# Deeper software pipeline for the node phase, with separate residual buffers and split loads, and edge projections issued one pair ahead on the tensor engine

A Trainium2 kernel in raw Bass, reviewed for correctness before it was run.

## The reference

~~~python
import numpy as np
import jax
import jax.numpy as jnp
def _softmax(x, axis=-1):
    return jax.nn.softmax(x, axis=axis)
def _gelu(x):
    return jax.nn.gelu(x, approximate=True)
def _silu(x):
    return jax.nn.silu(x)
def _sigmoid(x):
    return jax.nn.sigmoid(x)
def _layernorm(x, axis=-1, eps=1e-05):
    m = jnp.mean(x, axis=axis, keepdims=True)
    v = jnp.var(x, axis=axis, keepdims=True)
    return (x - m) / jnp.sqrt(v + eps)
def _scatter_add(tgt, idx, src, axis=0):
    return tgt.at[idx].add(src)
def _segment_sum(src, seg, n):
    return jax.ops.segment_sum(src, seg, n)
kernel_name = 'mk_gnn_resnorm_d1_gnn_r8_0c3a28'
def setup_inputs(seed: int=0):
    np.random.seed(seed)
    _w = jnp.asarray
    def _rec_inputs():
        import jax
        import jax.numpy as jnp
        _gk = jax.random.key(seed)
        x = -0.000202 + 1 * jax.random.normal(jax.random.fold_in(_gk, 1), (12500, 128), jnp.float32)
        src = jax.random.randint(jax.random.fold_in(_gk, 2), (200000,), 0, 12500, jnp.int32)
        dst = jnp.minimum((12500 * jax.random.uniform(jax.random.fold_in(_gk, 3), (200000,)) ** 2.0).astype(jnp.int32), 99999)
        _o = jnp.argsort(dst, stable=True)
        src = src[_o]
        dst = dst[_o]
        edge_attr_128 = 7.68618e-05 + 1.00005 * jax.random.normal(jax.random.fold_in(_gk, 11), (200000, 128), jnp.float32)
        return (x, src, dst, edge_attr_128)
    x, src, dst, edge_attr_128 = _rec_inputs()
    def _L0_gnn_setup():
        import jax, jax.numpy as jnp
        import numpy as np
        HIDDEN = 128
        HEADS = 8
        HEAD_DIM = HIDDEN // HEADS
        N_NODES = 6250
        N_EDGES = 62500
        key = jax.random.key(seed)
        ks = jax.random.split(key, 12)
        s = 1.0 / np.sqrt(HIDDEN)
        inp = {'edge_state': jax.random.normal(ks[0], (N_NODES, HIDDEN), jnp.float32), 'lg_edge_index': jax.random.randint(ks[1], (2, N_EDGES), 0, N_NODES, jnp.int64), 'angle_emb': jax.random.normal(ks[2], (N_EDGES, HIDDEN), jnp.float32), 'Wq': jax.random.normal(ks[3], (HIDDEN, HIDDEN), jnp.float32) * s, 'bq': jnp.zeros((HIDDEN,), jnp.float32), 'Wk': jax.random.normal(ks[4], (HIDDEN, HIDDEN), jnp.float32) * s, 'bk': jnp.zeros((HIDDEN,), jnp.float32), 'Wv': jax.random.normal(ks[5], (HIDDEN, HIDDEN), jnp.float32) * s, 'bv': jnp.zeros((HIDDEN,), jnp.float32), 'We': jax.random.normal(ks[6], (HIDDEN, HIDDEN), jnp.float32) * s, 'Wskip': jax.random.normal(ks[7], (HIDDEN, HIDDEN), jnp.float32) * s, 'bskip': jnp.zeros((HIDDEN,), jnp.float32), 'Wbeta': jax.random.normal(ks[8], (3 * HIDDEN, 1), jnp.float32) * s, 'ln_gamma': jnp.ones((HIDDEN,), jnp.float32), 'ln_beta': jnp.zeros((HIDDEN,), jnp.float32)}
        return inp
    _L0_gnn_all = _L0_gnn_setup()
    _L0_gnn_in = {k: v for k, v in _L0_gnn_all.items() if k in ('Wq', 'bq', 'Wk', 'bk', 'Wv', 'bv', 'We', 'Wskip', 'bskip', 'Wbeta', 'ln_gamma', 'ln_beta')}
    del _L0_gnn_all
    return {'x': x, 'src': src, 'dst': dst, 'edge_attr_128': edge_attr_128, 'L0_gnn_Wq': _L0_gnn_in['Wq'], 'L0_gnn_bq': _L0_gnn_in['bq'], 'L0_gnn_Wk': _L0_gnn_in['Wk'], 'L0_gnn_bk': _L0_gnn_in['bk'], 'L0_gnn_Wv': _L0_gnn_in['Wv'], 'L0_gnn_bv': _L0_gnn_in['bv'], 'L0_gnn_We': _L0_gnn_in['We'], 'L0_gnn_Wskip': _L0_gnn_in['Wskip'], 'L0_gnn_bskip': _L0_gnn_in['bskip'], 'L0_gnn_Wbeta': _L0_gnn_in['Wbeta'], 'L0_gnn_ln_gamma': _L0_gnn_in['ln_gamma'], 'L0_gnn_ln_beta': _L0_gnn_in['ln_beta']}
def reference(x, src, dst, edge_attr_128, L0_gnn_Wq, L0_gnn_bq, L0_gnn_Wk, L0_gnn_bk, L0_gnn_Wv, L0_gnn_bv, L0_gnn_We, L0_gnn_Wskip, L0_gnn_bskip, L0_gnn_Wbeta, L0_gnn_ln_gamma, L0_gnn_ln_beta):
    import jax
    import jax.numpy as jnp
    def _L0_gnn_ref(edge_state, lg_edge_index, angle_emb, Wq, bq, Wk, bk, Wv, bv, We, Wskip, bskip, Wbeta, ln_gamma, ln_beta):
        import jax, jax.numpy as jnp
        import numpy as np
        HIDDEN = 128
        HEADS = 8
        HEAD_DIM = HIDDEN // HEADS
        N_NODES = 6250
        N_EDGES = 62500
        N = edge_state.shape[0]
        H, D = (HEADS, HEAD_DIM)
        src = lg_edge_index[0]
        dst = lg_edge_index[1]
        q = (edge_state @ Wq + bq).reshape(N, H, D)
        k = (edge_state @ Wk + bk).reshape(N, H, D)
        v = (edge_state @ Wv + bv).reshape(N, H, D)
        e = (angle_emb @ We).reshape(-1, H, D)
        k_e = k[src] + e
        v_e = v[src] + e
        alpha = jnp.einsum('ehd,ehd->eh', q[dst], k_e) / jnp.sqrt(jnp.float32(D))
        m = jax.ops.segment_max(alpha, dst, num_segments=N)
        a = jnp.exp(alpha - m[dst])
        z = jax.ops.segment_sum(a, dst, num_segments=N)
        attn = a / z[dst]
        out = jax.ops.segment_sum(attn[:, :, None] * v_e, dst, num_segments=N)
        out = out.reshape(N, H * D)
        x_r = edge_state @ Wskip + bskip
        beta = jax.nn.sigmoid(jnp.concatenate([out, x_r, out - x_r], axis=-1) @ Wbeta)
        out = beta * x_r + (1.0 - beta) * out
        mu = jnp.mean(out, axis=-1, keepdims=True)
        var = jnp.mean(jnp.square(out - mu), axis=-1, keepdims=True)
        out = (out - mu) / jnp.sqrt(var + 1e-05) * ln_gamma + ln_beta
        return edge_state + jax.nn.relu(out)
    edge_index = jnp.stack([src, dst])
    x = _layernorm(x + _L0_gnn_ref(x, edge_index, edge_attr_128, L0_gnn_Wq, L0_gnn_bq, L0_gnn_Wk, L0_gnn_bk, L0_gnn_Wv, L0_gnn_bv, L0_gnn_We, L0_gnn_Wskip, L0_gnn_bskip, L0_gnn_Wbeta, L0_gnn_ln_gamma, L0_gnn_ln_beta), axis=-1)
    return x
_drawn_inputs = setup_inputs
def setup_inputs(seed=0):
    import zlib
    import numpy as np
    out = dict(_drawn_inputs(seed))
    spreads = {'L0_gnn_bq': (0.0, 0.386),
     'L0_gnn_bk': (0.0, 0.8),
     'L0_gnn_bv': (0.0, 0.1),
     'L0_gnn_bskip': (0.0, 0.1),
     'L0_gnn_ln_gamma': (1.0, 0.2),
     'L0_gnn_ln_beta': (0.0, 0.1)}
    factors = {}
    for name, (base, spread) in spreads.items():
        noise = np.random.default_rng([zlib.crc32(name.encode()), seed]).standard_normal(out[name].shape)
        drawn = base * np.exp(spread * noise) if base else spread * noise
        out[name] = jnp.asarray(drawn.astype(out[name].dtype))
    for name, factor in factors.items():
        out[name] = (out[name] * factor).astype(out[name].dtype)
    return out
~~~

## The kernel before

This version passed the check below.

Parts that the change does not touch are left out, as marked.

~~~python
from contextlib import ExitStack
import concourse.bass as bass
from concourse import mybir
F32 = mybir.dt.float32
BF16 = mybir.dt.bfloat16
I32 = mybir.dt.int32
ALU = mybir.AluOpType
ACT = mybir.ActivationFunctionType
AX_X = mybir.AxisListType.X
RMAX = bass.bass_isa.ReduceOp.max
P = 128
H = 8
D = 16
C = H * D
N_NODES = 12500
N_EDGES = 200000
TILES_G = 4
EDGES_G = TILES_G * P
TILES_Q = 2 * TILES_G
PAIRS = 2 * -(-N_EDGES // (4 * EDGES_G))
GROUPS = 2 * PAIRS
TILES = GROUPS * TILES_G
EDGES = TILES * P
BLOCKS = 99
ROWS = BLOCKS * P
OUT_BLOCKS = 98
AC = C + H
PAIR = TILES_Q * P
EPS = 1e-5
RANGE = 60.0
BIG = 1e30
TB = 3
TSLOTS = 3
FB = 7
W_DMAS = 12
ZERO_DMAS = 11
ZERO_W = BLOCKS * AC // ZERO_DMAS
def build(nc, xT, x, eaT, srcT, dstT, dst, w, out):
    ctx = ExitStack()
    with ctx:
        def sb(name, shape, dt=F32):
            return ctx.enter_context(nc.sbuf_tensor(name, shape, dt))
        def ps(name, shape):
            return ctx.enter_context(nc.psum_tensor(name, shape, F32))
        def sem(name):
            return ctx.enter_context(nc.semaphore(name))
        kv_tab = nc.dram_tensor("kv_tab", (ROWS, 2 * C), F32).ap()
        q_tab = nc.dram_tensor("q_tab", (ROWS, C), F32).ap()
        sum_tab = nc.dram_tensor("sum_tab", (ROWS, AC), F32).ap()
        max_tab = nc.dram_tensor("max_tab", (ROWS, H), F32).ap()
        rel_row = nc.dram_tensor("rel_row", (1, EDGES), BF16).ap()
# ... lines 52 to 136 left out
        carve = [0]
        def part(*shape):
            size = 1
            for n in shape:
                size *= n
            view = logit[:, carve[0]:carve[0] + size]
            carve[0] += size
            if len(shape) == 1:
                return view
            names = ["a", "b", "c"][:len(shape)]
            return view.rearrange(f"p ({' '.join(names)}) -> p {' '.join(names)}", **dict(zip(names, shape)))
        n_sum = [part(FB, AC) for _ in range(2)]
        n_x = [part(FB, C) for _ in range(2)]
        n_xt = [part(FB * P) for _ in range(2)]
        n_att = [part(FB, C) for _ in range(2)]
        n_skip = [part(FB, C + 1) for _ in range(2)]
        n_junk = part(FB * C).rearrange("p (k c) -> p k c", k=FB)
        n_rz = sb("n_rz", [P, 2, FB, H])
        n_gate = sb("n_gate", [P, 2, 3, FB])
        n_bn = sb("n_bn", [P, 2, FB, 6])
        n_mv = sb("n_mv", [P, 2, 2, FB, 2])
        n_var = sb("n_var", [P, 2, 2, FB])
        n_inv = sb("n_inv", [P, 2, 2, FB])
        n_off = sb("n_off", [P, 2, 2, FB])
        power = sb("power", [P, FB])
        w_ld = sem("w_ld")
        ix_ld = sem("ix_ld")
# ... lines 164 to 205 left out
        logit_ok = sem("logit_ok")
        top_ok = sem("top_ok")
        negp_ok = sem("negp_ok")
        max_ok = sem("max_ok")
        hoten_ok = sem("hoten_ok")
        wv_ok = sem("wv_ok")
        shift_ok = sem("shift_ok")
        sums_st = sem("sums_st")
        n_ld = [sem(f"n_ld{p}") for p in range(2)]
        g_low_ok = sem("g_low_ok")
        g_init = sem("g_init")
        g_io = [sem(f"g_io{k}") for k in range(2)]
        g_ld = sem("g_ld")
        g_idx_ok = sem("g_idx_ok")
        g_get = [sem(f"g_get{k}") for k in range(4)]
        g_go = sem("g_go")
        g_pe = sem("g_pe")
        g_dve = sem("g_dve")
        g_act = sem("g_act")
        slot_free = sem("slot_free")
        store_free = sem("store_free")
        stats_in = sem("stats_in")
        n_mm = sem("n_mm")
        z_ok = sem("z_ok")
        rz_ok = sem("rz_ok")
        att_ok = sem("att_ok")
        skip_ok = sem("skip_ok")
        diff_ok = sem("diff_ok")
# ... lines 234 to 264 left out
        G_OWN, G_EXP, G_WV, G_DVE = 4, 18, 20, 23
        batches = OUT_BLOCKS // FB
        @block.sync
        def _(sp):
# ... lines 269 to 309 left out
            def window(g):
                return sp.value_load(dst_line[:, bass.ds(g * EDGES_G, 1)], min_val=0, max_val=N_NODES)
            def load(q, par, reuse):
                if reuse:
                    sp.wait_ge(e_ok, 2 * q - 2)
                    sp.wait_ge(row_ok, 2 * q - 2)
                    sp.wait_ge(q_ok, 2 * q - 2)
                sp.dma_start(ea[:, par, :], eaT[:, bass.ds(q * PAIR, PAIR)]).then_inc(ea_ld[par], 16)
                sp.dma_start(row[:, par, :], rel_row[:, bass.ds(q * PAIR, PAIR)]).then_inc(row_ld[par], 16)
                for u in range(2):
                    sp.dma_start(q_win[:, 2 * par + u, :], q_tab[bass.ds(window(2 * q + u), P), :]
                                 ).then_inc(qw_ld[par], 16)
            def store(q, par, ordered=(True, True)):
                for u in range(2):
                    g = 2 * q + u
# ... lines 325 to 327 left out
                    else:
# ... lines 329 to 331 left out
                        sp.sem_inc(store_free, 1)
                    sp.dma_start(sum_tab[bass.ds(w0, P), :], sums[:, 2 * par + u, :]).then_inc(sums_st, 16)
            with sp.If(grouped):
                load(0, 0, False)
# ... lines 336 to 342 left out
                with sp.Fori(3, loops) as i:
                    load(2 * i, 0, True)
                    store(2 * i - 4, 0)
                    load(2 * i + 1, 1, True)
                    store(2 * i - 3, 1)
                for q in range(PAIRS - 4, PAIRS):
                    store(q, q % 2)
                sp.wait_ge(sums_st, 16 * GROUPS)
            sp.wait_ge(wide_ok, 1)
            general = sp.value_load(wide[0:1, 0:1], min_val=0, max_val=1)
            with sp.If(general):
                for k in range(ZERO_DMAS):
                    sp.dma_start(sum_zero[:, k * ZERO_W:(k + 1) * ZERO_W], zeros[:, :]).then_inc(g_init, 16)
                sp.wait_ge(g_low_ok, 1)
                sp.dma_start(max_tab.rearrange("(p j) h -> p (j h)", p=P), g_low).then_inc(g_init, 16)
                def tile_load(t):
                    sp.dma_start(g_ea, eaT[:, bass.ds(t * P, P)]).then_inc(g_ld, 16)
                    sp.dma_start(g_dst, dst_line[:, bass.ds(t * P, P)].to_broadcast([P, P])).then_inc(g_ld, 16)
                tile_load(0)
                with sp.Fori(1, TILES) as t:
                    for k in range(2):
                        sp.wait_ge(g_io[k], 16 * t)
                    tile_load(t)
                sp.wait_ge(g_init, 16 * (ZERO_DMAS + 1))
                for k in range(2):
                    sp.wait_ge(g_io[k], 16 * TILES)
            def node_load(b, p):
                blocks = bass.ds(b * FB, FB)
                sp.dma_start(n_sum[p], sum_rows[:, blocks, :]).then_inc(n_ld[p], 16)
                sp.dma_start(n_x[p], x_rows[:, blocks, :]).then_inc(n_ld[p], 16)
                sp.dma_start(n_xt[p], xT[:, bass.ds(b * (FB * P), FB * P)]).then_inc(n_ld[p], 16)
            def node_store(b, p):
                sp.wait_ge(norm_ok[1], b + 1)
                sp.dma_start(out_rows[:, bass.ds(b * FB, FB), :], n_x[p]).then_inc(n_out[p], 16)
            node_load(0, 0)
            node_load(1, 1)
            with sp.Fori(0, batches // 2 - 1) as i:
                for p in range(2):
                    node_store(2 * i + p, p)
                    sp.wait_ge(n_out[p], 16 * (i + 1))
                    sp.sem_inc(store_free, 1)
                    node_load(2 * i + p + 2, p)
            node_store(batches - 2, 0)
            node_store(batches - 1, 1)
            for p in range(2):
                sp.wait_ge(n_out[p], 16 * (batches // 2))
        @block.gpsimd
        def _(pool):
            pool.memset(zeros[:, :], 0.0).then_inc(zeros_ok, 1)
            pool.iota(iota_pn[:, :], [[-1, P]], base=0, channel_multiplier=1,
                      allow_small_or_imprecise_dtypes=True).then_inc(iota_ok, 1)
# ... lines 394 to 402 left out
            for j in range(TSLOTS):
                pool.wait_ge(tab_st[j], 32 * tab_rounds)
            def gather(q, par, i, reuse):
                if reuse:
                    for u in range(2):
                        pool.wait_ge(kv_ld[2 * par + u], 16 * TILES_G * i)
                pool.tensor_copy(idx[:, par, :], src_all[:, bass.ds(q * TILES_Q, TILES_Q)]).then_inc(idx_ok, 1)
                pool.wait_ge(idx_ok, q + 1)
                if reuse:
# ... lines 412 to 433 left out
            with pool.If(general):
                def tile_rows(t):
                    pool.sem_inc(g_go, 1)
                    pool.tensor_copy(g_idx[:, 0:1], src_all[:, bass.ds(t, 1)]).then_inc(g_idx_ok, 1)
                    pool.tensor_copy(g_idx[:, 1:2], dst_all[:, bass.ds(t, 1)]).then_inc(g_idx_ok, 1)
                    pool.wait_ge(g_idx_ok, 2 * t + 2)
                    pool.sem_inc(g_go, 1)
# ... lines 441 to 446 left out
                    pool.wait_ge(g_dve, G_DVE * (t + 1))
                    pool.sem_inc(g_go, 1)
                    for k, (table, of) in enumerate(((sum_tab, g_new), (max_tab, g_max[:, :]))):
                        pool.indirect_dma_start(
                            out=table[:, :], out_offset=bass.IndirectOffsetOnAxis(ap=g_put[:, :], axis=0),
                            in_=of, in_offset=None, bounds_check=ROWS - 1, oob_is_err=False,
                        ).then_inc(g_io[k], 16)
                pool.wait_ge(g_init, 16 * (ZERO_DMAS + 1))
                tile_rows(0)
                with pool.Fori(1, TILES) as t:
                    for k in range(2):
                        pool.wait_ge(g_io[k], 16 * t)
                    tile_rows(t)
            pool.memset(power[:, :], -0.5).then_inc(power_ok, 1)
            pool.wait_ge(power_ok, 1)
            pool.wait_ge(w_ld, 16 * W_DMAS)
            def deviation(b, p, k):
                pool.wait_ge(mv_ok[k], b + 1)
                pool.sem_inc(power_ok, 1)
                pool.tensor_scalar(n_var[:, p, k, :], n_mv[:, p, k, :, 1], EPS, None, ALU.add).then_inc(var_ok[k], 1)
                pool.wait_ge(var_ok[k], b + 1)
                pool.tensor_tensor(n_inv[:, p, k, :], n_var[:, p, k, :], power[:, :], ALU.pow).then_inc(inv_ok[k], 1)
            def first_half(b, p):
                pool.wait_ge(skip_ok, b + 1)
                pool.wait_ge(att_ok, b + 1)
                pool.tensor_tensor(n_skip[p][:, :, 0:C], n_skip[p][:, :, 0:C], n_att[p], ALU.subtract
                                   ).then_inc(diff_ok, 1)
                deviation(b, p, 0)
            def second_half(b, p):
                pool.wait_ge(norm_ok[0], b + 1)
                pool.tensor_tensor(n_att[p], n_att[p], gamma[:, :].unsqueeze(1).to_broadcast([P, FB, C]), ALU.mult
                                   ).then_inc(gamma_ok, 1)
                deviation(b, p, 1)
            first_half(0, 0)
            with pool.Fori(0, batches // 2 - 1) as i:
                second_half(2 * i, 0)
                first_half(2 * i + 1, 1)
                second_half(2 * i + 1, 1)
                first_half(2 * i + 2, 0)
            second_half(batches - 2, 0)
            first_half(batches - 1, 1)
            second_half(batches - 1, 1)
        @block.tensor
        def _(pe):
            pe.wait_ge(setup, 2)
            pe.matmul(max_ps[:, 0:GROUPS], ones_f[:, :], first[:, :], start=True, stop=True).then_inc(first_mm, 1)
            pe.wait_ge(w_ok, 1)
            def table_step(i, j, reuse):
                pe.wait_ge(xt_ld[j], 16 * (i + 1))
                for b in range(TB):
                    if reuse:
                        pe.wait_ge(tab_ev, (i * TSLOTS + j - 1) * TB + b + 1)
                    pe.matmul(tab_banks[b][:, 0:3 * C], xt_buf[:, j, b * P:(b + 1) * P], w_kvq[:, :],
                              start=True, stop=True).then_inc(tab_mm, 1)
            for j in range(TSLOTS):
                table_step(0, j, j > 0)
            with pe.Fori(1, tab_rounds) as i:
                for j in range(TSLOTS):
                    table_step(i, j, True)
            pe.wait_ge(flag_ok, 1)
            grouped = pe.value_load(flag[0:1, 0:1], min_val=0, max_val=1)
            pe.wait_ge(tab_ev, BLOCKS)
            def spread_row(q, par, u, i, first_use=False):
                g = 2 * q + u
                if u == 0:
                    pe.wait_ge(row_ld[par], 16 * (i + 1))
                if not (first_use and par == 0 and u == 0):
                    pe.wait_ge(dist_ok, g)
                pe.matmul(row_ps[:, :], ones_b[:, :], row[:, par, u * EDGES_G:(u + 1) * EDGES_G],
                          start=True, stop=True).then_inc(row_ok, 1)
            def edge_part(q, par, u, i, first_use):
                g = 2 * q + u
                if u == 0:
                    pe.wait_ge(ea_ld[par], 16 * (i + 1))
                if not (first_use and par == 0):
                    pe.wait_ge(kve_ok, g - 1)
                for t in range(TILES_G):
                    mm = pe.matmul(e_ps[u][:, t * P:(t + 1) * P],
                                   ea[:, par, (u * TILES_G + t) * P:(u * TILES_G + t + 1) * P], we[:, :],
                                   start=True, stop=True)
                mm.then_inc(e_ok, 1)
            def q_spread(q, par, u, i, first_use):
                g = 2 * q + u
                if u == 0:
                    pe.wait_ge(qw_ld[par], 32 * (i + 1))
                pe.wait_ge(hotne_ok, g + 1)
                if not (first_use and par == 0):
                    pe.wait_ge(prod_ok, g - 1)
                for t in range(TILES_G):
# ... lines 536 to 538 left out
            def top_row(q, first_use=False):
                pe.wait_ge(top_ok, q + 1)
                if not first_use:
                    pe.wait_ge(negp_ok, q)
                pe.transpose(max_ps[0:1, 0:P], top[:, :], ident[:, :]).then_inc(topT_ok, 1)
            def max_spread(q, first_use=False):
                pe.wait_ge(max_ok, q + 2)
                if not first_use:
                    pe.wait_ge(negm_ok, q)
                pe.matmul(max_ps[:, 256:258], ones_f[:, :], neg_max[:, :], start=True, stop=True).then_inc(maxb_ok, 1)
            def node_sums(q, par, u, first_use=False):
# ... lines 550 to 552 left out
                pe.wait_ge(wv_ok, g + 1)
                if not first_use:
                    pe.wait_ge(sums_ok, g)
                for t in range(TILES_G):
                    pe.matmul(sum_ps[u][:, 0:AC], hot_en[:, s, t, :], wv[:, s, t, :], start=(t == 0), stop=False)
                pe.wait_ge(shift_ok, g + 1)
                pe.wait_ge(sums_ok, g + 1)
                pe.matmul(sum_ps[u][:, 0:AC], shift[:, u, :], sums[:, (s + 3) % 4, :],
                          start=False, stop=True).then_inc(sum_ok, 1)
            def step(q, par, i, first_use=False, last=False):
                before = not (first_use and par == 0)
                edge_part(q, par, 0, i, first_use)
                edge_part(q, par, 1, i, first_use)
                if before:
                    top_row(q - 1, first_use)
                    max_spread(q - 1, first_use)
                q_spread(q, par, 0, i, first_use)
                q_spread(q, par, 1, i, first_use)
                for u in range(2):
                    if not last:
                        spread_row(q + 1, 1 - par, u, i + par)
                    if before:
                        node_sums(q - 1, 1 - par, u, first_use)
            with pe.If(grouped):
                spread_row(0, 0, 0, 0, True)
                spread_row(0, 0, 1, 0, True)
                step(0, 0, 0, True)
                step(1, 1, 0, True)
                with pe.Fori(1, loops - 1) as i:
                    step(2 * i, 0, i)
                    step(2 * i + 1, 1, i)
                step(PAIRS - 2, 0, loops - 1)
                step(PAIRS - 1, 1, loops - 1, last=True)
                top_row(PAIRS - 1)
                max_spread(PAIRS - 1)
# ... lines 588 to 590 left out
            general = pe.value_load(wide[0:1, 0:1], min_val=0, max_val=1)
            with pe.If(general):
                with pe.Fori(0, TILES) as t:
                    pe.wait_ge(g_ld, 32 * t + 32)
                    pe.matmul(e_ps[0][:, 0:C], g_ea, we[:, :], start=True, stop=True).then_inc(g_pe, 1)
                    pe.wait_ge(g_dve, G_DVE * t + G_OWN)
                    for h in range(H):
                        mm = pe.matmul(q_ps[h // 4][:, (h % 4) * P:(h % 4 + 1) * P], g_own[:, h, :], ident[:, :],
                                       start=True, stop=True)
                    mm.then_inc(g_pe, 1)
                    pe.wait_ge(g_dve, G_DVE * t + G_WV)
                    pe.matmul(sum_ps[0][:, 0:AC], g_same, g_wv, start=True, stop=True).then_inc(g_pe, 1)
            pe.wait_ge(wskip_ok, 2)
            def skip_project(b, p, i, reuse):
                pe.wait_ge(n_ld[p], 48 * (i + 1))
                if reuse:
                    pe.wait_ge(skip_ok, b)
                for k in range(FB):
                    to = skip_banks[k // 3][:, (k % 3) * (C + 1):(k % 3 + 1) * (C + 1)]
                    pe.matmul(to, n_xt[p][:, k * P:(k + 1) * P], wskip[:, :], start=True, stop=False)
                    mm = pe.matmul(to, ones_f[:, :], skip_row[:, :], start=False, stop=True)
                mm.then_inc(n_mm, 1)
            skip_project(0, 0, 0, False)
            skip_project(1, 1, 0, True)
            with pe.Fori(1, batches // 2) as i:
                skip_project(2 * i, 0, i, True)
                skip_project(2 * i + 1, 1, i, True)
        @block.scalar
        def _(act):
# ... lines 620 to 622 left out
            act.wait_ge(setup, 7)
            def one_hot(q, par, u, reuse, first_use=False):
                g = 2 * q + u
                act.wait_ge(row_ok, g + 1)
                if not (first_use and par == 0):
                    act.wait_ge(hotne_ok, g - 1)
                act.activation(dist[:, u, :], row_ps[:, :], ACT.Abs, bias=neg_p[:, :]).then_inc(dist_ok, 1)
# ... lines 630 to 632 left out
                act.activation(hot_ne[:, 2 * par + u, :], dist[:, u, :], ACT.Relu, bias=1.0, scale=-1.0
                               ).then_inc(hotne_ok, 1)
            def edge_one_hot(q, par, u, reuse, first_use=False):
                g = 2 * q + u
                s = 2 * par + u
                if not (first_use and par == 0):
                    act.wait_ge(hoten_ok, g - 1)
                for t in range(TILES_G):
                    last = act.activation(dist_en[:, u, t, :], iota_n[:, :], ACT.Abs,
                                          bias=neg_rel[:, bass.ds(g * TILES_G + t, 1)])
                last.then_inc(disten_ok, 1)
                act.wait_ge(disten_ok, g + 1)
                if reuse:
# ... lines 646 to 671 left out
            reused = [False]
            def step(q, par, reuse=True, first_use=False, last=False):
                before = not (first_use and par == 0)
                if before:
# ... lines 676 to 685 left out
                edge_one_hot(q, par, 1, reuse, first_use)
            with act.If(grouped):
                one_hot(0, 0, 0, False, True)
                one_hot(0, 0, 1, False, True)
# ... lines 690 to 693 left out
                step(3, 1)
                with act.Fori(2, loops - 1) as i:
                    step(2 * i, 0)
                    step(2 * i + 1, 1)
                step(PAIRS - 2, 0)
                step(PAIRS - 1, 1, last=True)
                weights(PAIRS - 1, 1)
                sums_out(PAIRS - 1, 1, 0)
                sums_out(PAIRS - 1, 1, 1)
            act.wait_ge(wide_ok, 1)
            general = act.value_load(wide[0:1, 0:1], min_val=0, max_val=1)
            with act.If(general):
                with act.Fori(0, TILES) as t:
                    act.wait_ge(g_dve, G_DVE * t + G_EXP)
                    act.activation(g_exp[:, :, :], g_exp[:, :, :], ACT.Exp).then_inc(g_act, 1)
            def skip_out(b, p, i, reuse):
                act.wait_ge(n_mm, b + 1)
                if reuse:
                    act.wait_ge(mix_ok, b - 1)
                for k in range(0, FB, 3):
                    n = min(3, FB - k)
                    last = act.copy(n_skip[p][:, k:k + n, :],
                                    skip_banks[k // 3][:, 0:n * (C + 1)].rearrange("p (k c) -> p k c", c=C + 1))
                last.then_inc(skip_ok, 1)
                act.wait_ge(n_ld[p], 48 * (i + 1))
                act.mul(n_x[p], n_x[p], 2.0).then_inc(twice_ok, 1)
            def gate_exp(b, p):
                act.wait_ge(total_ok, b + 1)
                act.activation(n_gate[:, p, 2, :], n_gate[:, p, 1, :], ACT.Exp, scale=-1.0).then_inc(gexp_ok, 1)
            def norm(b, p, k, rows):
                act.wait_ge(off_ok[k], b + 1)
                for j in range(FB):
                    last = act.activation(rows[p][:, j, :], rows[p][:, j, :], ACT.Identity,
                                          bias=n_off[:, p, k, j:j + 1], scale=n_inv[:, p, k, j:j + 1])
                last.then_inc(norm_ok[k], 1)
            def node_step(b, p, i, reuse=True, before=True):
                skip_out(b, p, i, reuse)
                gate_exp(b, p)
                if before:
                    norm(b - 1, 1 - p, 1, n_x)
                norm(b, p, 0, n_att)
            node_step(0, 0, 0, False, False)
            node_step(1, 1, 0, False)
            with act.Fori(1, batches // 2) as i:
                node_step(2 * i, 0, i)
                node_step(2 * i + 1, 1, i)
            norm(batches - 1, 1, 1, n_x)
        @block.vector
        def _(dve):
            dve.memset(ones_f[:, :], 1.0)
            dve.memset(ones_b[:, :], 1.0)
            dve.memset(one_col[:, :], 1.0)
            dve.memset(neg_max[:, :], BIG).then_inc(max_ok, 1)
            dve.memset(sums[:, :, :], 0.0).then_inc(sums_ok, 1)
            dve.wait_ge(iota_ok, 2)
            dve.tensor_scalar(ident[:, :], iota_pn[:, :], 0.0, None, ALU.is_equal).then_inc(ident_ok, 1)
# ... lines 750 to 766 left out
            dve.wait_ge(setup, 7)
            dve.tensor_reduce(bad[:, 0:1], neg_rel[:, :], AX_X, ALU.max).then_inc(low_ok, 1)
            dve.tensor_reduce(bad[:, 1:2], neg_rel[:, :], AX_X, ALU.min, negate=True).then_inc(low_ok, 1)
            dve.tensor_reduce(bad[:, 2:3], delta[:, :], AX_X, ALU.min, negate=True).then_inc(low_ok, 1)
            dve.wait_ge(low_ok, 3)
            dve.tensor_scalar(bad[:, 1:2], bad[:, 1:2], float(1 - P), None, ALU.add).then_inc(setup, 1)
            dve.wait_ge(setup, 8)
            dve.tensor_reduce(bad[:, 3:4], bad[:, 0:3], AX_X, ALU.max).then_inc(setup, 1)
            dve.wait_ge(w_ld, 16 * W_DMAS)
            dve.tensor_tensor(w_out[:, :], wbeta[:, 0, :], wbeta[:, 2, :], ALU.add).then_inc(gate_ok, 1)
            dve.tensor_tensor(w_skip[:, :], wbeta[:, 1, :], wbeta[:, 2, :], ALU.subtract).then_inc(gate_ok, 1)
            dve.tensor_scalar(b_kvq[:, 2 * C:3 * C], b_kvq[:, 2 * C:3 * C], D ** -0.5, None, ALU.mult).then_inc(bq_ok, 1)
# ... lines 779 to 781 left out
            dve.wait_ge(bq_ok, 1)
            def table_step(i, j, reuse):
                if reuse:
                    dve.wait_ge(tab_st[j], 32 * i)
                for b in range(TB):
                    dve.wait_ge(tab_mm, (i * TSLOTS + j) * TB + b + 1)
                    dve.tensor_tensor(tab_buf[:, j, b, :], tab_banks[b][:, 0:3 * C], b_kvq[:, :],
                                      ALU.add).then_inc(tab_ev, 1)
            for j in range(TSLOTS):
                table_step(0, j, False)
# ... lines 792 to 795 left out
            grouped = dve.value_load(flag[0:1, 0:1], min_val=0, max_val=1)
            def keys_values(q, par, u, i, reuse):
                g = 2 * q + u
                s = 2 * par + u
# ... lines 800 to 804 left out
                dve.tensor_tensor(kve[:, s, :, :, :], kv[:, s, :, :].rearrange("p t (a c) -> p t a c", a=2),
                                  e4.to_broadcast([P, TILES_G, 2, C]), ALU.add).then_inc(kve_ok, 1)
            def products(q, par, u, first_use):
                g = 2 * q + u
# ... lines 809 to 816 left out
            def logits(q, par, u):
                g = 2 * q + u
                dve.wait_ge(prod_ok, g + 1)
                dve.tensor_reduce(logit[:, bass.ds(g * (TILES_G * H), TILES_G * H)],
                                  prod[:, u, :].rearrange("p (h d) -> p h d", d=D), AX_X, ALU.add).then_inc(logit_ok, 1)
            def pair_top(q, first_use=False):
                dve.wait_ge(logit_ok, 2 * q + 2)
                if not first_use:
                    dve.wait_ge(topT_ok, q)
                dve.tensor_reduce(top[:, :], logit[:, bass.ds(q * (TILES_Q * H), TILES_Q * H)], AX_X,
                                  ALU.max).then_inc(top_ok, 1)
            def pair_max(q, par, first_use=False):
                dve.wait_ge(topT_ok, q + 1)
                dve.tensor_reduce(neg_pair[:, :], max_ps[0:1, 0:P], AX_X, ALU.max, negate=True).then_inc(negp_ok, 1)
                dve.wait_ge(negp_ok, q + 1)
                dve.wait_ge(max_ok, q + 1)
                if not first_use:
                    dve.wait_ge(maxb_ok, q)
                dve.tensor_tensor(neg_max[:, par:par + 1], neg_max[:, 1 - par:2 - par], neg_pair[:, :],
                                  ALU.min).then_inc(max_ok, 1)
            def weighted(q, par, u, reuse):
                g = 2 * q + u
                s = 2 * par + u
# ... lines 840 to 871 left out
            with dve.If(grouped):
# ... lines 873 to 883 left out
                shifts(PAIRS - 1, 1, 1)
                dve.tensor_reduce(spread[:, 0:1], logit[:, :], AX_X, ALU.max).then_inc(wide_steps, 1)
                dve.tensor_reduce(spread[:, 1:2], logit[:, :], AX_X, ALU.min, negate=True).then_inc(wide_steps, 1)
            with dve.Else():
                dve.memset(spread[:, 0:2], BIG).then_inc(wide_steps, 2)
            dve.wait_ge(spread_ok, 1)
            dve.tensor_tensor(spread[:, 0:1], spread[:, 2:3], spread[:, 3:4], ALU.add).then_inc(wide_steps, 1)
            dve.wait_ge(wide_steps, 3)
            dve.tensor_scalar(wide[:, :], spread[:, 0:1], RANGE, 0.0, ALU.is_le, ALU.is_equal).then_inc(wide_ok, 1)
            dve.wait_ge(wide_ok, 1)
            general = dve.value_load(wide[0:1, 0:1], min_val=0, max_val=1)
            def general_tile(t):
# ... lines 896 to 938 left out
                dve.wait_ge(g_pe, 3 * t + 3)
                link(dve.tensor_tensor(g_new, sum_ps[0][:, 0:AC], g_old, ALU.add))
                assert done[0] == G_DVE
            with dve.If(general):
                dve.memset(g_low, -BIG).then_inc(g_low_ok, 1)
                with dve.Fori(0, TILES) as t:
                    general_tile(t)
            dve.wait_ge(gate_ok, 2)
            dve.tensor_tensor_reduce(skip_junk[:, :], wskip[:, 0:C], w_skip[:, :], 1.0, 0.0, ALU.mult, ALU.add,
                                     wskip[:, C:C + 1]).then_inc(wskip_ok, 1)
            dve.tensor_copy(skip_row[:, 0:C], bskip[0:1, :])
            dve.wait_ge(wskip_ok, 1)
            dve.tensor_tensor_reduce(skip_junk[0:1, :], bskip[0:1, :], w_skip[0:1, :], 1.0, 0.0, ALU.mult, ALU.add,
                                     skip_row[:, C:C + 1]).then_inc(wskip_ok, 1)
            def heads(ap):
                return ap.rearrange("p b (h d) -> p b h d", d=D)
            def attention(b, p, i):
                dve.wait_ge(n_ld[p], 48 * (i + 1))
                dve.tensor_scalar(n_rz[:, p, :, :], n_sum[p][:, :, C:AC], 1e-30, None, ALU.max).then_inc(z_ok, 1)
                dve.wait_ge(z_ok, b + 1)
                dve.reciprocal(n_rz[:, p, :, :], n_rz[:, p, :, :]).then_inc(rz_ok, 1)
                dve.wait_ge(rz_ok, b + 1)
                dve.tensor_tensor(heads(n_att[p]), heads(n_sum[p][:, :, 0:C]),
                                  n_rz[:, p, :, :].unsqueeze(3).to_broadcast([P, FB, H, D]), ALU.mult
                                  ).then_inc(att_ok, 1)
            def gate_score(b, p):
                dve.wait_ge(att_ok, b + 1)
                for k in range(FB):
                    last = dve.tensor_tensor_reduce(n_junk[:, k, :], n_att[p][:, k, :], w_out[:, :], 1.0, 0.0, ALU.mult,
                                                    ALU.add, n_gate[:, p, 0, k:k + 1])
                last.then_inc(score_ok, 1)
                dve.wait_ge(skip_ok, b + 1)
                dve.wait_ge(score_ok, b + 1)
                dve.tensor_tensor(n_gate[:, p, 1, :], n_gate[:, p, 0, :], n_skip[p][:, :, C], ALU.add
                                  ).then_inc(total_ok, 1)
            def mix(b, p):
                dve.wait_ge(gexp_ok, b + 1)
                dve.tensor_scalar(n_gate[:, p, 2, :], n_gate[:, p, 2, :], 1.0, None, ALU.add).then_inc(gden_ok, 1)
                dve.wait_ge(gden_ok, b + 1)
                dve.reciprocal(n_gate[:, p, 2, :], n_gate[:, p, 2, :]).then_inc(gate_done, 1)
                dve.wait_ge(diff_ok, b + 1)
                dve.wait_ge(gate_done, b + 1)
                for k in range(FB):
                    last = dve.scalar_tensor_tensor(n_att[p][:, k, :], n_skip[p][:, k, 0:C], n_gate[:, p, 2, k:k + 1],
                                                    n_att[p][:, k, :], ALU.mult, ALU.add)
                last.then_inc(mix_ok, 1)
                dve.wait_ge(mix_ok, b + 1)
                statistics(b, p, 0, n_att)
            def statistics(b, p, k, rows):
                for j in range(FB):
                    last = dve.bn_stats(n_bn[:, k, j, :], rows[p][:, j, :])
                last.then_inc(bn_ok[k], 1)
                dve.wait_ge(bn_ok[k], b + 1)
                dve.sem_inc(stats_in, 1)
                for j in range(FB):
                    last = dve.bn_aggr(n_mv[:, p, k, j, :], n_bn[:, k, j, :])
                last.then_inc(mv_ok[k], 1)
            def offsets(b, p, k):
                dve.wait_ge(mv_ok[k], b + 1)
                dve.wait_ge(inv_ok[k], b + 1)
                dve.scalar_tensor_tensor(n_off[:, p, k, :], n_mv[:, p, k, :, 0], -1.0, n_inv[:, p, k, :],
                                         ALU.mult, ALU.mult).then_inc(off_ok[k], 1)
            def residual(b, p):
                dve.wait_ge(gamma_ok, b + 1)
                dve.tensor_tensor(n_att[p], n_att[p], beta_ln[:, :].unsqueeze(1).to_broadcast([P, FB, C]), ALU.add
                                  ).then_inc(beta_ok, 1)
                dve.wait_ge(twice_ok, b + 1)
                dve.wait_ge(beta_ok, b + 1)
                dve.scalar_tensor_tensor(n_x[p], n_att[p], 0.0, n_x[p], ALU.max, ALU.add).then_inc(res_ok, 1)
                dve.wait_ge(res_ok, b + 1)
                statistics(b, p, 1, n_x)
            def node_step(b, p, i, before=True):
                attention(b, p, i)
                gate_score(b, p)
                if before:
                    residual(b - 1, 1 - p)
                mix(b, p)
                if before:
                    offsets(b - 1, 1 - p, 1)
                offsets(b, p, 0)
            node_step(0, 0, 0, False)
            node_step(1, 1, 0)
            with dve.Fori(1, batches // 2) as i:
                node_step(2 * i, 0, i)
                node_step(2 * i + 1, 1, i)
            residual(batches - 1, 1)
            offsets(batches - 1, 1, 1)
_WEIGHTS = ("Wq", "bq", "Wk", "bk", "Wv", "bv", "We", "Wskip", "bskip", "Wbeta", "ln_gamma", "ln_beta")
def kernel(**inputs):
    import numpy as np
    import concourse.bacc as bacc
    from concourse.bass_utils import run_bass_kernel_spmd
    x = np.zeros((ROWS, C), np.float32)
    x[:N_NODES] = inputs["x"]
    ea = np.zeros((C, EDGES), np.float32)
# ... lines 1034 to 1048 left out
    aps = {n: nc.dram_tensor(n, a.shape, mybir.dt.from_np(a.dtype), kind="ExternalInput").ap()
           for n, a in arrays.items()}
    out = nc.dram_tensor("out", (OUT_BLOCKS * P, C), F32, kind="ExternalOutput").ap()
# ... lines 1052 to 1056 left out
~~~

## The change

The node phase is re-pipelined so that the two normalisations of neighbouring batches overlap. The residual gets its own double buffer `n_res`, the loads of `x` are split from the loads of sums and transposed rows (`x_ld` beside `n_ld`), and each engine's node step is reordered so that batch b+1 starts while batches b-1 and b-2 finish. In the grouped edge phase the tensor engine now projects the edge attributes of pair q+1 during step q, so that the vector engine finds `e_ps` ready at the start of the next pair.

~~~diff
--- before.py
+++ after.py
@@ -146,8 +146,9 @@
             names = ["a", "b", "c"][:len(shape)]
             return view.rearrange(f"p ({' '.join(names)}) -> p {' '.join(names)}", **dict(zip(names, shape)))
         n_sum = [part(FB, AC) for _ in range(2)]
         n_x = [part(FB, C) for _ in range(2)]
+        n_res = [part(FB, C) for _ in range(2)]
         n_xt = [part(FB * P) for _ in range(2)]
         n_att = [part(FB, C) for _ in range(2)]
         n_skip = [part(FB, C + 1) for _ in range(2)]
         n_junk = part(FB * C).rearrange("p (k c) -> p k c", k=FB)
@@ -211,8 +212,9 @@
         wv_ok = sem("wv_ok")
         shift_ok = sem("shift_ok")
         sums_st = sem("sums_st")
         n_ld = [sem(f"n_ld{p}") for p in range(2)]
+        x_ld = [sem(f"x_ld{p}") for p in range(2)]
         g_low_ok = sem("g_low_ok")
         g_init = sem("g_init")
         g_io = [sem(f"g_io{k}") for k in range(2)]
         g_ld = sem("g_ld")
@@ -365,24 +367,43 @@
                     tile_load(t)
                 sp.wait_ge(g_init, 16 * (ZERO_DMAS + 1))
                 for k in range(2):
                     sp.wait_ge(g_io[k], 16 * TILES)
-            def node_load(b, p):
+            def load_sums(b, p):
                 blocks = bass.ds(b * FB, FB)
                 sp.dma_start(n_sum[p], sum_rows[:, blocks, :]).then_inc(n_ld[p], 16)
-                sp.dma_start(n_x[p], x_rows[:, blocks, :]).then_inc(n_ld[p], 16)
                 sp.dma_start(n_xt[p], xT[:, bass.ds(b * (FB * P), FB * P)]).then_inc(n_ld[p], 16)
+            def load_x(b, p):
+                sp.dma_start(n_x[p], x_rows[:, bass.ds(b * FB, FB), :]).then_inc(x_ld[p], 16)
             def node_store(b, p):
                 sp.wait_ge(norm_ok[1], b + 1)
-                sp.dma_start(out_rows[:, bass.ds(b * FB, FB), :], n_x[p]).then_inc(n_out[p], 16)
-            node_load(0, 0)
-            node_load(1, 1)
-            with sp.Fori(0, batches // 2 - 1) as i:
-                for p in range(2):
-                    node_store(2 * i + p, p)
-                    sp.wait_ge(n_out[p], 16 * (i + 1))
-                    sp.sem_inc(store_free, 1)
-                    node_load(2 * i + p + 2, p)
+                sp.dma_start(out_rows[:, bass.ds(b * FB, FB), :], n_res[p]).then_inc(n_out[p], 16)
+            def node_step(b, p, store=True, x=True, sums_too=True):
+                if store:
+                    node_store(b - 2, p)
+                if x:
+                    sp.wait_ge(res_ok, b)
+                    load_x(b + 1, 1 - p)
+                if sums_too:
+                    sp.wait_ge(att_ok, b + 2)
+                    sp.wait_ge(n_mm, b + 2)
+                    load_sums(b + 3, 1 - p)
+            load_sums(0, 0)
+            load_sums(1, 1)
+            load_x(0, 0)
+            load_x(1, 1)
+            sp.wait_ge(att_ok, 1)
+            sp.wait_ge(n_mm, 1)
+            load_sums(2, 0)
+            node_step(0, 0, store=False, x=False)
+            node_step(1, 1, store=False)
+            with sp.Fori(1, batches // 2 - 2) as i:
+                node_step(2 * i, 0)
+                node_step(2 * i + 1, 1)
+            node_step(batches - 4, 0)
+            node_step(batches - 3, 1, sums_too=False)
+            node_step(batches - 2, 0, sums_too=False)
+            node_step(batches - 1, 1, x=False, sums_too=False)
             node_store(batches - 2, 0)
             node_store(batches - 1, 1)
             for p in range(2):
                 sp.wait_ge(n_out[p], 16 * (batches // 2))
@@ -465,28 +486,35 @@
                 pool.sem_inc(power_ok, 1)
                 pool.tensor_scalar(n_var[:, p, k, :], n_mv[:, p, k, :, 1], EPS, None, ALU.add).then_inc(var_ok[k], 1)
                 pool.wait_ge(var_ok[k], b + 1)
                 pool.tensor_tensor(n_inv[:, p, k, :], n_var[:, p, k, :], power[:, :], ALU.pow).then_inc(inv_ok[k], 1)
-            def first_half(b, p):
+            def difference(b, p):
                 pool.wait_ge(skip_ok, b + 1)
                 pool.wait_ge(att_ok, b + 1)
                 pool.tensor_tensor(n_skip[p][:, :, 0:C], n_skip[p][:, :, 0:C], n_att[p], ALU.subtract
                                    ).then_inc(diff_ok, 1)
-                deviation(b, p, 0)
-            def second_half(b, p):
+            def scale(b, p):
                 pool.wait_ge(norm_ok[0], b + 1)
                 pool.tensor_tensor(n_att[p], n_att[p], gamma[:, :].unsqueeze(1).to_broadcast([P, FB, C]), ALU.mult
                                    ).then_inc(gamma_ok, 1)
-                deviation(b, p, 1)
-            first_half(0, 0)
-            with pool.Fori(0, batches // 2 - 1) as i:
-                second_half(2 * i, 0)
-                first_half(2 * i + 1, 1)
-                second_half(2 * i + 1, 1)
-                first_half(2 * i + 2, 0)
-            second_half(batches - 2, 0)
-            first_half(batches - 1, 1)
-            second_half(batches - 1, 1)
+            def node_step(b, p, before=True, after=True):
+                if before:
+                    scale(b - 1, 1 - p)
+                deviation(b, p, 0)
+                if after:
+                    difference(b + 1, 1 - p)
+                if before:
+                    deviation(b - 1, 1 - p, 1)
+            difference(0, 0)
+            node_step(0, 0, before=False)
+            node_step(1, 1)
+            with pool.Fori(1, batches // 2 - 1) as i:
+                node_step(2 * i, 0)
+                node_step(2 * i + 1, 1)
+            node_step(batches - 2, 0)
+            node_step(batches - 1, 1, after=False)
+            scale(batches - 1, 1)
+            deviation(batches - 1, 1, 1)
         @block.tensor
         def _(pe):
             pe.wait_ge(setup, 2)
             pe.matmul(max_ps[:, 0:GROUPS], ones_f[:, :], first[:, :], start=True, stop=True).then_inc(first_mm, 1)
@@ -517,9 +545,9 @@
             def edge_part(q, par, u, i, first_use):
                 g = 2 * q + u
                 if u == 0:
                     pe.wait_ge(ea_ld[par], 16 * (i + 1))
-                if not (first_use and par == 0):
+                if not first_use:
                     pe.wait_ge(kve_ok, g - 1)
                 for t in range(TILES_G):
                     mm = pe.matmul(e_ps[u][:, t * P:(t + 1) * P],
                                    ea[:, par, (u * TILES_G + t) * P:(u * TILES_G + t + 1) * P], we[:, :],
@@ -560,10 +588,8 @@
                 pe.matmul(sum_ps[u][:, 0:AC], shift[:, u, :], sums[:, (s + 3) % 4, :],
                           start=False, stop=True).then_inc(sum_ok, 1)
             def step(q, par, i, first_use=False, last=False):
                 before = not (first_use and par == 0)
-                edge_part(q, par, 0, i, first_use)
-                edge_part(q, par, 1, i, first_use)
                 if before:
                     top_row(q - 1, first_use)
                     max_spread(q - 1, first_use)
                 q_spread(q, par, 0, i, first_use)
@@ -572,11 +598,14 @@
                     if not last:
                         spread_row(q + 1, 1 - par, u, i + par)
                     if before:
                         node_sums(q - 1, 1 - par, u, first_use)
+                    if not last:
+                        edge_part(q + 1, 1 - par, u, i + par, first_use and par == 0)
             with pe.If(grouped):
-                spread_row(0, 0, 0, 0, True)
-                spread_row(0, 0, 1, 0, True)
+                for u in range(2):
+                    spread_row(0, 0, u, 0, True)
+                    edge_part(0, 0, u, 0, True)
                 step(0, 0, 0, True)
                 step(1, 1, 0, True)
                 with pe.Fori(1, loops - 1) as i:
                     step(2 * i, 0, i)
@@ -601,9 +630,9 @@
                     pe.wait_ge(g_dve, G_DVE * t + G_WV)
                     pe.matmul(sum_ps[0][:, 0:AC], g_same, g_wv, start=True, stop=True).then_inc(g_pe, 1)
             pe.wait_ge(wskip_ok, 2)
             def skip_project(b, p, i, reuse):
-                pe.wait_ge(n_ld[p], 48 * (i + 1))
+                pe.wait_ge(n_ld[p], 32 * (i + 1))
                 if reuse:
                     pe.wait_ge(skip_ok, b)
                 for k in range(FB):
                     to = skip_banks[k // 3][:, (k % 3) * (C + 1):(k % 3 + 1) * (C + 1)]
@@ -705,40 +734,48 @@
             with act.If(general):
                 with act.Fori(0, TILES) as t:
                     act.wait_ge(g_dve, G_DVE * t + G_EXP)
                     act.activation(g_exp[:, :, :], g_exp[:, :, :], ACT.Exp).then_inc(g_act, 1)
-            def skip_out(b, p, i, reuse):
+            def skip_out(b, p, reuse=True):
                 act.wait_ge(n_mm, b + 1)
                 if reuse:
                     act.wait_ge(mix_ok, b - 1)
                 for k in range(0, FB, 3):
                     n = min(3, FB - k)
                     last = act.copy(n_skip[p][:, k:k + n, :],
                                     skip_banks[k // 3][:, 0:n * (C + 1)].rearrange("p (k c) -> p k c", c=C + 1))
                 last.then_inc(skip_ok, 1)
-                act.wait_ge(n_ld[p], 48 * (i + 1))
-                act.mul(n_x[p], n_x[p], 2.0).then_inc(twice_ok, 1)
             def gate_exp(b, p):
                 act.wait_ge(total_ok, b + 1)
                 act.activation(n_gate[:, p, 2, :], n_gate[:, p, 1, :], ACT.Exp, scale=-1.0).then_inc(gexp_ok, 1)
+            def twice_x(p, i):
+                act.wait_ge(x_ld[p], 16 * (i + 1))
+                act.mul(n_x[p], n_x[p], 2.0).then_inc(twice_ok, 1)
             def norm(b, p, k, rows):
                 act.wait_ge(off_ok[k], b + 1)
                 for j in range(FB):
                     last = act.activation(rows[p][:, j, :], rows[p][:, j, :], ACT.Identity,
                                           bias=n_off[:, p, k, j:j + 1], scale=n_inv[:, p, k, j:j + 1])
                 last.then_inc(norm_ok[k], 1)
-            def node_step(b, p, i, reuse=True, before=True):
-                skip_out(b, p, i, reuse)
-                gate_exp(b, p)
+            def node_step(b, p, i, before=True, reuse=True, after=True):
                 if before:
-                    norm(b - 1, 1 - p, 1, n_x)
+                    norm(b - 2, p, 1, n_res)
+                if after:
+                    skip_out(b + 1, 1 - p, reuse)
+                    gate_exp(b + 1, 1 - p)
                 norm(b, p, 0, n_att)
-            node_step(0, 0, 0, False, False)
-            node_step(1, 1, 0, False)
-            with act.Fori(1, batches // 2) as i:
+                twice_x(p, i)
+            skip_out(0, 0, False)
+            gate_exp(0, 0)
+            node_step(0, 0, 0, before=False, reuse=False)
+            node_step(1, 1, 0, before=False)
+            with act.Fori(1, batches // 2 - 1) as i:
                 node_step(2 * i, 0, i)
                 node_step(2 * i + 1, 1, i)
-            norm(batches - 1, 1, 1, n_x)
+            node_step(batches - 2, 0, batches // 2 - 1)
+            node_step(batches - 1, 1, batches // 2 - 1, after=False)
+            norm(batches - 2, 0, 1, n_res)
+            norm(batches - 1, 1, 1, n_res)
         @block.vector
         def _(dve):
             dve.memset(ones_f[:, :], 1.0)
             dve.memset(ones_b[:, :], 1.0)
@@ -952,9 +989,9 @@
                                      skip_row[:, C:C + 1]).then_inc(wskip_ok, 1)
             def heads(ap):
                 return ap.rearrange("p b (h d) -> p b h d", d=D)
             def attention(b, p, i):
-                dve.wait_ge(n_ld[p], 48 * (i + 1))
+                dve.wait_ge(n_ld[p], 32 * (i + 1))
                 dve.tensor_scalar(n_rz[:, p, :, :], n_sum[p][:, :, C:AC], 1e-30, None, ALU.max).then_inc(z_ok, 1)
                 dve.wait_ge(z_ok, b + 1)
                 dve.reciprocal(n_rz[:, p, :, :], n_rz[:, p, :, :]).then_inc(rz_ok, 1)
                 dve.wait_ge(rz_ok, b + 1)
@@ -997,32 +1034,47 @@
                 dve.wait_ge(mv_ok[k], b + 1)
                 dve.wait_ge(inv_ok[k], b + 1)
                 dve.scalar_tensor_tensor(n_off[:, p, k, :], n_mv[:, p, k, :, 0], -1.0, n_inv[:, p, k, :],
                                          ALU.mult, ALU.mult).then_inc(off_ok[k], 1)
-            def residual(b, p):
+            def residual(b, p, reuse, i):
                 dve.wait_ge(gamma_ok, b + 1)
                 dve.tensor_tensor(n_att[p], n_att[p], beta_ln[:, :].unsqueeze(1).to_broadcast([P, FB, C]), ALU.add
                                   ).then_inc(beta_ok, 1)
                 dve.wait_ge(twice_ok, b + 1)
                 dve.wait_ge(beta_ok, b + 1)
-                dve.scalar_tensor_tensor(n_x[p], n_att[p], 0.0, n_x[p], ALU.max, ALU.add).then_inc(res_ok, 1)
+                if reuse:
+                    dve.wait_ge(n_out[p], 16 * i)
+                dve.scalar_tensor_tensor(n_res[p], n_att[p], 0.0, n_x[p], ALU.max, ALU.add).then_inc(res_ok, 1)
+            def second_statistics(b, p):
                 dve.wait_ge(res_ok, b + 1)
-                statistics(b, p, 1, n_x)
-            def node_step(b, p, i, before=True):
-                attention(b, p, i)
-                gate_score(b, p)
+                statistics(b, p, 1, n_res)
+            def node_step(b, p, i, reuse=True, before=2, after=True):
+                mix(b, p)
+                if before == 2:
+                    offsets(b - 2, p, 1)
                 if before:
-                    residual(b - 1, 1 - p)
-                mix(b, p)
+                    residual(b - 1, 1 - p, reuse, i + p - 1)
+                if after:
+                    attention(b + 1, 1 - p, i + p)
+                offsets(b, p, 0)
+                if after:
+                    gate_score(b + 1, 1 - p)
                 if before:
-                    offsets(b - 1, 1 - p, 1)
-                offsets(b, p, 0)
-            node_step(0, 0, 0, False)
-            node_step(1, 1, 0)
-            with dve.Fori(1, batches // 2) as i:
+                    second_statistics(b - 1, 1 - p)
+            attention(0, 0, 0)
+            gate_score(0, 0)
+            node_step(0, 0, 0, before=0)
+            node_step(1, 1, 0, reuse=False, before=1)
+            node_step(2, 0, 1, reuse=False)
+            node_step(3, 1, 1)
+            with dve.Fori(2, batches // 2 - 1) as i:
                 node_step(2 * i, 0, i)
                 node_step(2 * i + 1, 1, i)
-            residual(batches - 1, 1)
+            node_step(batches - 2, 0, batches // 2 - 1)
+            node_step(batches - 1, 1, batches // 2 - 1, after=False)
+            offsets(batches - 2, 0, 1)
+            residual(batches - 1, 1, True, batches // 2 - 1)
+            second_statistics(batches - 1, 1)
             offsets(batches - 1, 1, 1)
 _WEIGHTS = ("Wq", "bq", "Wk", "bk", "Wv", "bv", "We", "Wskip", "bskip", "Wbeta", "ln_gamma", "ln_beta")
 def kernel(**inputs):
     import numpy as np
~~~

## The check

The check is the build for the chip, then a run in the instruction-level simulator with its race detector on. The run must end, and the outputs must be finite and agree with the reference within bounds. The ways it can end:

A. it passes
B. a data race: two accesses to the same memory (SBUF, PSUM or DRAM) that nothing orders, a PSUM bank conflict among them
C. a semaphore race: a wait that different increments can meet, or an increment or clear that is not ordered with a wait and can change what the wait sees
D. deadlock or hang: instructions wait on each other for ever, whether the build finds the cycle, the simulator stops, or the run times out
E. NaN or inf turns up in an output or on the way
F. wrong values: finite, but they differ from the reference by more than the check allows
G. a read of memory that was never written or still holds another tile's data, or an access out of bounds
H. the build refuses the kernel: no space, an operand or instruction that the hardware rules do not allow, or a check of the builder such as low-precision accumulation
I. the chip stops the program with an error

## The review, before the run

Constants: `batches` is 14, PAIRS 196, GROUPS 392.

**Space.** `logit` must hold TILES*H = 12544 floats per partition. The carve is now 1904 + 4*1792 + 1806 + 896 = 11774, so `n_res` fits.

**Node loads.**
- `load_sums` covers batches 0..13 and `load_x` covers 0..13, once each.
- `n_ld[p]` gains 32 per batch, and both waiters use `32 * (i + 1)`.
- Batch b+2 loads only after `att_ok` and `n_mm` reach b+1, so the vector and tensor engines have both passed their `n_ld` waits. No later increment can satisfy an earlier wait.
- `n_x[p]` is reloaded after `res_ok` for its last reader, and that residual waited on `twice_ok`.

**`n_res`.** The residual of batch 2i waits for `n_out[0] >= 16*i`, and batch 2i+1 waits for `n_out[1] >= 16*i`. That is exactly the earlier stores of the slot. Batches 0 and 1 skip the wait correctly.

**Small tiles.**
- `n_inv[p,1]` is rewritten after `scale(b)` has seen `norm_ok[0]`. On the scalar engine that comes after `norm(b-2, p, 1, n_res)`.
- `n_off`, `n_mv`, `n_gate`, `n_skip` and the shared `n_bn[k]` are each ordered by a wait between last read and next write.
- `n_att[p]` is rewritten by `attention(b+1)` after `residual(b-1)`, behind the `rz_ok` wait.

**Deadlock in the node phase.** Walking step b gives no cycle: mix(b) needs the exp and difference from step b-1, offsets(b-2) feeds norm(b-2), and residual(b-1) needs the store of b-3 from sync step b-1. The tail closes: residual(13) needs six stores on slot 1, the last being batch 11.

**Edge phase, least trusted.** `edge_part` writes `e_ps[u]`, indexed by u alone, so group g overwrites group g-2. The guard is `pe.wait_ge(kve_ok, g - 1)`: `keys_values` of group g-2 must have read the bank.

- Before, the guard was skipped under `first_use and par == 0`, with `par` the pair's own parity. Only pair 0 skipped it. Pair 1 was called with `first_use` true but par 1, and it waited.
- Now the guard is `if not first_use`, and the call is `edge_part(q + 1, 1 - par, u, i + par, first_use and par == 0)`. Here `par` is the parity of step q, not of pair q+1.
- In `step(0, 0, 0, True)` the argument is True while the pair projected is 1. Groups 2 and 3 skip `kve_ok >= 1` and `kve_ok >= 2`.
- The prologue has already filled `e_ps[0]` and `e_ps[1]` with groups 0 and 1, so this is the second use of both banks.

Another path might order them. Before group 2 the tensor engine waits on `qw_ld[0]`, `hotne_ok` up to 2, `row_ld[1]`, `dist_ok >= 2` and `ea_ld[1]`. These come from sync DMAs and the scalar engine's one-hots, not from `keys_values`. `q_spread` skips `prod_ok` in this step, and `top_row`, `max_spread` and `node_sums` do not run because `before` is false.

Nothing therefore orders the matmul into `e_ps[0]` after the vector engine's `kve` add for group 0. That add also needs the gathered `kv` rows, so it may well run late. The same holds for `e_ps[1]`. The Trainium skill's PSUM page says concurrent access by two engines to one bank and quadrant is a collision, not arbitrated. Even without overlap in time, group 0 could be added to group 2's projection.

From `step(1, 1, 0, True)` onward the argument is False and the guard returns. Restoring the wait for pair 1 would not deadlock, since `keys_values(0)` needs only `e_ok` and gathers already independent of it.

With the race detector on, the unordered write and read should be reported before any output is compared.

A 5%, B 87%, C 1%, D 2%, E 0.5%, F 3%, G 0.5%, H 0.5%, I 0.5%

Forecast: B

## The result

The version failed with a data race.

~~~text
PsumBankConflict: PSUM bank conflict (core 0): PE WRITE(e_ps0) and the earlier DVE READ(e_ps0) both use PSUM bank 0, partitions 0-31, and nothing orders them: the earlier instruction is DVE instruction #124 and engine PE is only synchronized with DVE instructions through #123. Two engines may not access one 2048-byte PSUM bank within the same 32-partition quadrant at the same time, reads included and whether or not their bytes overlap (here partitions 0-127 on DVE and 0-127 on PE): the bank is one single-ported RAM per partition and the hardware does not arbitrate. On trn2 the NEFF runs to completion and NRT reports TRAINIUM_NC_ERROR_TYPE_PSUM_COLLISION (NRT_EXEC_COMPLETED_WITH_ERR, code 1004), a colliding read can return corrupted data and a colliding Activation or DVE write is mostly dropped; measured for every pairing of a PE write, an Activation read or write and a DVE read or write in one block, clean across quadrants and across banks. Order the two with a semaphore wait, or put them on different banks. (neuron-cc's scheduler fences such pairs, in a pass concourse does not run; Tile serializes the accesses to each PSUM bank.)
Prior Instruction I-2955 : DVE TensorTensor wait:S[e_ok]>=1 out=[dt.float32@kve_set:[[4096, 128], [1, 1024]]] in=[dt.float32@kv_set:[[4096, 128], [1, 1024]], dt.float32@e_ps0_set:[[512, 128], [128, 4], [0, 2], [1, 128]]] op=AluOpType.add  update:S[kve_ok]++1
Current Instruction I-1637 :  PE Matmult wait:S[ea_ld1]>=16 out=[dt.float32@e_ps0_set:[[512, 128], [1, 128]]] in=[dt.float32@we_set:[[128, 128], [1, 128]], dt.float32@ea_set+1024:[[2048, 128], [1, 128]]] start_tensor_calc=True stop_tensor_calc=True tile_size=(128, 128) tile_position=(0, 0) 
~~~

## The repair

A later version passed the same check. Against the failing version:

~~~diff
--- before.py
+++ after.py
@@ -594,19 +594,19 @@
                     max_spread(q - 1, first_use)
                 q_spread(q, par, 0, i, first_use)
                 q_spread(q, par, 1, i, first_use)
                 for u in range(2):
                     if not last:
                         spread_row(q + 1, 1 - par, u, i + par)
                     if before:
                         node_sums(q - 1, 1 - par, u, first_use)
                     if not last:
-                        edge_part(q + 1, 1 - par, u, i + par, first_use and par == 0)
+                        edge_part(q + 1, 1 - par, u, i + par, False)
             with pe.If(grouped):
                 for u in range(2):
                     spread_row(0, 0, u, 0, True)
                     edge_part(0, 0, u, 0, True)
                 step(0, 0, 0, True)
                 step(1, 1, 0, True)
                 with pe.Fori(1, loops - 1) as i:
                     step(2 * i, 0, i)
                     step(2 * i + 1, 1, i)
~~~

## Why

`edge_part` writes the bank `e_ps[u]`, which depends on u alone, so group g overwrites what group g-2 left there. The vector engine's `keys_values` reads that bank in its `kve` add and then raises `kve_ok`. The matmuls must therefore wait for `kve_ok` to reach g-1 before the bank is used a second time.

In the version before the change, `if not (first_use and par == 0)` tested the parity of the pair being projected. Pair 0 skipped the wait. Pair 1 was reached through `step(1, 1, 0, True)` with par 1, so groups 2 and 3 waited for `kve_ok` at 1 and 2.

The change made two moves. The guard became `if not first_use:`, and the projection of pair q+1 moved into step q as `edge_part(q + 1, 1 - par, u, i + par, first_use and par == 0)`. There `par` is the parity of step q. In `step(0, 0, 0, True)` the last argument is True while the pair being projected is 1. Groups 2 and 3 then skip the wait. The prologue had already used both banks for groups 0 and 1, so this is the second use by `edge_part`, not the first.

The tool message matches this instance:

- The matmul waits on `S[ea_ld1]>=16`, which is `16 * (i + 1)` with i = 0 and parity 1. It reads `ea_set+1024`, the start of the parity-1 half, since a pair holds 1024 columns. This is the first matmul of group 2.
- The vector instruction waits on `S[e_ok]>=1`, reads `e_ps0` and starts at the beginning of `kv` and `kve`. This is the add of group 0.
- "Engine PE is only synchronized with DVE instructions through #123" says that no chain of waits reaches that add, which is #124.

The message calls the vector read the earlier one, so in this run the simulator met it first. What failed is that nothing guaranteed that order.

Between the prologue and group 2 the tensor engine's printed waits are on `qw_ld[0]`, `hotne_ok`, `row_ld[1]`, `dist_ok` and `ea_ld[1]`. None of these follows from group 0's `kve` add. `top_row`, `max_spread` and `node_sums` do not run in that step because `before` is False, and `prod_ok` is skipped.

The repair replaces `first_use and par == 0` with `False` in that call. The expression was True only in `step(0, 0, 0, True)`, so only the calls for groups 2 and 3 change, and they now wait for `kve_ok` at 1 and 2. The two prologue calls keep True, which is right because no earlier group has used the banks, and `pe.wait_ge(tab_ev, BLOCKS)` stands ahead of them in case the table phase shares those banks.

This is a cure. The wait makes each matmul follow the read it would disturb, and the version passed. No cycle appears: groups 0 and 1 are projected before the wait.

No other line of the diff takes part in this fault. The node phase, with `n_res`, `x_ld`, the reordered steps and the new wait counts, is the same in the passing version.

The evidence does not settle what instruction #123 was, or whether the two accesses overlapped in time in the failing run. The same wait is skipped for `e_ps[1]`, group 3 against group 1, but the run reported nothing for it, and some scalar-engine lines behind `dist_ok` are not printed.

## On a chip

It can do harm on a chip. The Trainium skill's PSUM page says that a matmul write and a VectorE read of one bank and quadrant at the same time raise a collision error and can return wrong data. By the code, a matmul that runs wholly before the add would also give one tile of group 0 the projection of a tile of group 2; no chip run is shown, so how often either happens is not known.

## The review in hindsight

The forecast was right, and for the reported reason. The deciding step was to evaluate the new argument for the one step where it is True: "`par` is the parity of step q, not of pair q+1". The review then counted the prologue as the first use of both banks, which turned the skipped wait into a skipped reuse guard.

It also looked for an indirect order, listing the tensor engine's waits before group 2, and found none that passes through `keys_values`. The tool agreed.

The remark that the add "may well run late" was not borne out as a timing in this run, where the detector names the read as the earlier access. The argument did not need it, because the missing order was enough.

## What to carry to other kernels

When a call is moved one iteration earlier in a pipeline, re-evaluate every first-use flag for the item now being processed, not for the step that issues it. Count the uses of each buffer from the prologue on, and look for other names of the same bank: a use that has a predecessor and skips the reuse wait needs another order after the predecessor's last read, such as a chain of waits or, on one engine, an explicit drain. In PSUM, check that each matmul into a reused bank waits, directly or through a chain of waits, for the instructions that last read that bank, since a read that merely tends to come first is not an order.
